# A change to a kernel

A Trainium2 kernel in raw Bass for eight cores. Each change is traced through the code before it is run; then its result is given, and at the end why.

## The inputs

From the reference program:

~~~python
kernel_name = 'mk_decoder_postln_d2_seqx_r8_21abf2'
~~~

The reference program's inputs, by name, type and shape, before any split over the cores:

~~~text
x: float32 [2, 512, 128]
ctx_768: float32 [2, 77, 96]
mask_1x1xSxS2_bk0: bool [1, 1, 512, 77]
L0_attn_ln_g: float32 [128]
L0_attn_ln_b: float32 [128]
L0_attn_Wq: float32 [128, 128]
L0_attn_bq: float32 [128]
L0_attn_Wk: float32 [128, 128]
L0_attn_bk: float32 [128]
L0_attn_Wv: float32 [128, 128]
L0_attn_bv: float32 [128]
L0_attn_Wo: float32 [128, 128]
L0_attn_bo: float32 [128]
L0_xattn_ln_gamma: float32 [128]
L0_xattn_ln_beta: float32 [128]
L0_xattn_Wq: float32 [128, 1024]
L0_xattn_Wkv: float32 [96, 2048]
L0_xattn_Wo: float32 [1024, 128]
L0_xattn_bo: float32 [128]
L0_ffn_shared_w1: float32 [512, 128]
L0_ffn_shared_b1: float32 [512]
L0_ffn_shared_w2: float32 [128, 512]
L0_ffn_shared_b2: float32 [128]
L0_ffn_router_w: float32 [8, 128]
L0_ffn_router_b: float32 [8]
L0_ffn_spec_w1: float32 [8, 512, 128]
L0_ffn_spec_b1: float32 [8, 512]
L0_ffn_spec_w2: float32 [8, 128, 512]
L0_ffn_spec_b2: float32 [8, 128]
L1_attn_ln_w: float32 [128]
L1_attn_ln_b: float32 [128]
L1_attn_Wq: float32 [128, 128]
L1_attn_Wk: float32 [128, 128]
L1_attn_Wv: float32 [128, 256]
L1_attn_Wb: float32 [128, 4]
L1_attn_o_norm_w: float32 [64]
L1_attn_Wo: float32 [256, 128]
L1_xattn_Wq: float32 [128, 128]
L1_xattn_bq: float32 [128]
L1_xattn_Wk: float32 [96, 128]
L1_xattn_bk: float32 [128]
L1_xattn_Wv: float32 [96, 128]
L1_xattn_bv: float32 [128]
L1_xattn_Wo: float32 [128, 128]
L1_xattn_bo: float32 [128]
L1_xattn_ln_gamma: float32 [128]
L1_xattn_ln_beta: float32 [128]
L1_ffn_gate_w: float32 [8, 128]
L1_ffn_expert_gate: float32 [8, 352, 128]
L1_ffn_expert_up: float32 [8, 352, 128]
L1_ffn_expert_down: float32 [8, 128, 352]
L1_ffn_shared_gate: float32 [352, 128]
L1_ffn_shared_up: float32 [352, 128]
L1_ffn_shared_down: float32 [128, 352]
~~~

## The kernel

This version passes the check below. Parts that the changes do not touch are left out, as marked.

~~~python
import numpy as np
import concourse.bass as bass
from concourse import mybir
from contextlib import ExitStack
FP = mybir.dt.float32
U32 = mybir.dt.uint32
I32 = mybir.dt.int32
U8 = mybir.dt.uint8
F16 = mybir.dt.float16
BF16 = mybir.dt.bfloat16
ALU = mybir.AluOpType
ACT = mybir.ActivationFunctionType
AX = mybir.AxisListType
CORES = 8
P = 128
B, S, D = 2, 512, 128
HT = S // P
OT = HT - 1
# ... lines 19 to 25 left out
E = 8
# ... lines 27 to 32 left out
GH, GK, GV = 4, 32, 64
CH = 32
HB = CH // 2
CT = P // CH
NC = S // CH
NM = HT * GH
EH = 16
EP = EH * CTX
EK = (EP + P - 1) // P
# ... lines 42 to 46 left out
KQ = HT + 1
KB = GH * GK + GH
W = (28, 2, 4, 14, 8, 22, 4, 1, 19, 3, 3, 12, 8, 3, 17, 3, 0, 5, 6, 0, 3, 2, 4, 4, 3)
XS, WS, HS = 2.0 ** 10, 2.0 ** 6, 2.0 ** 4
# ... lines 51 to 63 left out
TABS = [("head8", 128), ("low_incl", CH), ("low16", CH), ("ehead", EH),
# ... lines 65 to 70 left out
TTOT = _o
def program(nc, a):
    ctx = ExitStack()
    with ctx:
        def sb(name, shape, dt=FP):
            return ctx.enter_context(nc.sbuf_tensor(name, shape, dt))
        def sem(name):
            return ctx.enter_context(nc.semaphore(name))
        ps = ctx.enter_context(nc.psum_tensor("ps", [P, 8, 512], FP))
        ident = sb("ident", [P, P])
        tabs = sb("tabs", [P, TTOT])
# ... lines 82 to 102 left out
        def tab(n):
            return tabs[:, TOFF[n][0]:TOFF[n][0] + TOFF[n][1]]
# ... lines 105 to 116 left out
        sm = sb("sm", [P, 512])
        idx = sb("idx", [P, HT, 8], U32)
        comb = sb("comb", [P, HT, E])
        wscale = sb("wscale", [P, 1])
# ... lines 121 to 126 stand in the diff
            def __init__(self, room, at, size):
                self.at, self.room, self.size = at, room, size
            def __call__(self, *dims):
                n = int(np.prod(dims))
                v = self.room[:, self.at:self.at + n]
                self.at += n
# ... lines 133 to 137 left out
        FW = GU + C1 * D
        FROOM = NE * FW
        FSLOTS = 5
        ARENA = FROOM + 8064 + FSLOTS * FW
        arena = sb("arena", [P, ARENA])
        cut = Carve(arena, 0, ARENA)
# ... lines 144 to 147 left out
        cut = Carve(arena, 0, ARENA)
# ... lines 149 to 154 left out
        b_vo = cut(XK, P)
        b_pT = cut(XK, P)
        b_end = cut.at
        fw = arena[:, 0:FROOM].bitcast(F16).rearrange("p (s e f) -> p s e f", s=2, e=NE)
        cut = Carve(arena, FROOM, ARENA)
        hp = cut(2 * 2 * C0 * 512 // 2).bitcast(F16).rearrange("p (a s c n) -> p a s c n", a=2, s=2, n=512)
# ... lines 161 to 173 stand in the diff
        d_osq = d_r.rearrange("p t h w -> p (t h w)")[:, GH * GV:2 * GH * GV]
        d_end = cut.at
        assert max(b_end, d_end) <= ARENA - FSLOTS * FW
        f_stage = Carve(arena, ARENA - FSLOTS * FW, ARENA)(FSLOTS, FW)
        cut = Carve(arena, max(b_end, FROOM + 4096), ARENA - FSLOTS * FW)
# ... lines 179 to 185 stand in the diff
        assert cut.at <= INV_T[1]
        inv_a, inv_x = wx[:, 2048:2048 + HB * CH], wx[:, 3072:3072 + HB * CH]
        inv_back = inv_a.rearrange("p (j a m) -> p a m j", a=2, m=NM)
# ... lines 189 to 195 stand in the diff
        e_sq = sb("e_sq", [CTX, 128])
        VG = [(k, min(k + 3, EK)) for k in range(0, EK, 3)]
        FS = 4
        f_hid = flat[:, 0:FS * C1 * P].rearrange("p (a c n) -> p a c n", a=FS, c=C1)
        f_hp = flat[:, FS * C1 * P:2 * FS * C1 * P].bitcast(F16).rearrange("p (a s c n) -> p a s c n", a=FS, s=2, c=C1)
        f_xs = flat[:, 3072:3072 + P].bitcast(F16).rearrange("p (s n) -> p s n", s=2)
        c_stage = [flat[:, 2 * F0 * k:2 * F0 * (k + 1)] for k in range(4)] + [f_stage[:, k, 0:2 * F0] for k in range(FSLOTS)]
        sems = {}
        def s(name):
            if name not in sems:
                sems[name] = sem(name)
            return sems[name]
# ... lines 208 to 235 left out
        def need(eng, *names):
            for n in names:
                if n in LATER_NAMES:
                    eng.wait_ge(s("in_later"), 16 * len(LATER))
                elif n in BEHIND_NAMES:
                    eng.wait_ge(s("in_behind"), 16 * len(BEHIND))
                else:
                    eng.wait_ge(s("in_" + n), 16)
# ... lines 244 to 260 left out
        def c_high_done(eng, e):
            eng.wait_ge(s("c_whigh"), HIGH_ORDER.index(e) + 1)
# ... lines 263 to 279 left out
        def r_l(which):
            return sm[:, 64:64 + RTILES[which] * E].rearrange("p (t e) -> p t e", e=E)
        def r_e(which):
            return sm[:, 160:160 + RTILES[which] * E].rearrange("p (t e) -> p t e", e=E)
        beta = sm[:, 128:128 + NM]
# ... lines 285 to 296 stand in the diff
        def _(sp):
            for name, dst, src in LOADS:
                sp.dma_start(dst, src).then_inc(s("in_" + name), 16)
            for e in range(NE):
# ... lines 301 to 314 left out
            sp.dma_start(a["out"], res[:, OT, :]).then_inc(s("stored"), 16)
            sp.wait_ge(s("stored"), 16)
        @block.gpsimd
        def _(pool):
            nc.gpsimd.memset(wscale[:, :], WS).then_inc(s("w_scale"), 1)
            nc.gpsimd.memset(minus_half[:, :], -0.5).then_inc(s("w_scale"), 1)
            nc.gpsimd.memset(plus_half[:, :], 0.5).then_inc(s("w_scale"), 1)
            nc.gpsimd.memset(b_kT, 0.0).then_inc(s("b_zero"), 1)
            nc.gpsimd.memset(b_vT, 0.0).then_inc(s("b_zero"), 1)
            pool.wait_ge(s("w_scale"), 3)
            roots = [0]
            def root(n, v, y, rows=P):
                pool.wait_ge(s("v_ready"), roots[0] + 1)
                roots[0] += 1
                nc.gpsimd.tensor_tensor(y, v, minus_half[0:rows, 0:1].to_broadcast([rows, n]), ALU.pow).then_inc(
                    s("v_root"), 1)
            def weigh(u):
                pool.wait_ge(s("b_rs"), u + 1)
                nc.gpsimd.tensor_tensor(unit(u), unit(u), per_head(u, B_RS).unsqueeze(2).to_broadcast([P, UH, CTX]),
                                        ALU.mult).then_inc(s("b_prob"), 1)
            def c_scale(e):
                c_high_done(pool, e)
                stage = c_stage[e]
                nc.gpsimd.tensor_tensor(stage, stage, wscale[:, 0:1].to_broadcast([P, 2 * F0]), ALU.mult).then_inc(
                    s("c_scaled"), 1)
            def c_low_part(e):
                pool.wait_ge(s("c_scaled"), e - BY_DVE + 1)
                nc.gpsimd.tensor_tensor(cw[:, 1, e, :], c_stage[e], cw[:, 0, e, :],
                                        ALU.subtract).then_inc(s("c_split_pool"), 1)
            for at in range(2):
                root(HT, rt[:, 0, HT * at:HT * at + HT], rt[:, 2, HT * at:HT * at + HT])
            for u in range(UNITS):
                weigh(u)
                if 1 <= u <= 2 * (NE - BY_DVE):
                    (c_scale if u % 2 else c_low_part)(BY_DVE + (u - 1) // 2)
            root(1, K_SQ, K_ROOT, CTX)
            pool.wait_ge(s("c_acc"), NE)
# ... lines 352 to 363 stand in the diff
            need(pool, "wdo", "cols")
            nc.gpsimd.tensor_tensor(wdo[:, :, :], wdo[:, :, :],
                                    col("d_on").unsqueeze(1).to_broadcast([P, 2, 128]), ALU.mult).then_inc(
                s("d_wdo"), 1)
            pool.wait_ge(s("e_side"), 1)
# ... lines 369 to 373 left out
            for n, (k0, k1) in enumerate(VG):
                pool.wait_ge(s("e_side"), n + 2)
                nc.gpsimd.tensor_tensor(e_vb[:, k0:k1, :], e_vb[:, k0:k1, :], vm[:, k0:k1, :],
                                        ALU.mult).then_inc(s("e_vb"), 1)
            for e in range(BY_DVE_F, NE):
                pool.wait_ge(s("f_scaled"), e - BY_DVE_F + 1)
                nc.gpsimd.tensor_tensor(fw[:, 1, e, :], f_stage[:, e % FSLOTS, :], fw[:, 0, e, :],
                                        ALU.subtract).then_inc(s("f_split_pool"), 1)
# ... lines 382 to 384 left out
            for g in range(NE - 1):
                pool.wait_ge(s("f_high"), g + 1)
                nc.gpsimd.tensor_tensor(f_hp[:, g % FS, 1], f_hid[:, g % FS], f_hp[:, g % FS, 0],
                                        ALU.subtract).then_inc(s("f_low"), 1)
            root(1, V_ONE, Y_ONE)
        @block.scalar
        def _(act):
# ... lines 392 to 400 left out
            def high_c(e):
                act.wait_ge(s("in_stage%d" % e), 16)
                nc.scalar.activation(cw[:, 0, e, :], c_stage[e], ACT.Copy, scale=WS).then_inc(
                    s("c_whigh"), 1)
            def high_f(e):
                act.wait_ge(s("in_stage%d" % (len(c_stage) - FSLOTS + e % FSLOTS)), 16 * (e // FSLOTS + 2))
                nc.scalar.activation(fw[:, 0, e, :], f_stage[:, e % FSLOTS, :], ACT.Copy, scale=WS).then_inc(
                    s("f_whigh"), 1)
            def scale_f(e):
                act.wait_ge(s("f_whigh"), e + 1)
                stage = f_stage[:, e % FSLOTS, :]
                nc.scalar.activation(stage, stage, ACT.Copy, scale=WS).then_inc(s("f_scaled"), 1)
            def table(func):
                nc.scalar.activation(unused[:, :], wscale[:, :], func)
            act.wait_ge(s("w_scale"), 1)
# ... lines 416 to 486 left out
            def split_x(which, w, dst):
                use = (F, H)[which]
                act.wait_ge(s("turned"), use + 1)
                nc.scalar.activation(dst[:, 0, :], ps[:, TURN_BANK[use], 0:w], ACT.Copy, scale=XS).then_inc(
# ... lines 491 to 497 left out
            for g in range(NE):
                if g >= 2:
                    act.wait_ge(s("c_y"), g - 1)
                for c in range(C0 + 1):
                    if c < C0:
# ... lines 503 to 505 left out
                        nc.scalar.activation(hid[:, g % 2, c, :], ps[:, c, :], ACT.Gelu_apprx_tanh,
                                             bias=fb1[:, g, c:c + 1], scale=1.0 / (XS * WS)).then_inc(s("c_h"), 1)
                    if c >= 1:
                        act.wait_ge(s("c_h"), C0 * g + c)
                        nc.scalar.activation(hp[:, g % 2, 0, c - 1, :], hid[:, g % 2, c - 1, :], ACT.Copy,
                                             scale=HS).then_inc(s("c_high"), 1)
                if g == 0:
                    act.wait_ge(s("r_gap"), 1)
                    r_gap = sm[:, 300:300 + HT]
                    nc.scalar.activation(r_gap, r_gap, ACT.Tanh, scale=0.5).then_inc(s("r_tanh"), 1)
                if g == 1:
                    act.wait_ge(s("c_combT_ps"), 1)
                    nc.scalar.activation(combT[:, :], ps[0:E, 6, :], ACT.Copy, scale=WS * HS).then_inc(
# ... lines 519 to 529 left out
            for b in range(2):
                act.wait_ge(s("d_k_ps"), b + 1)
                nc.scalar.activation(d_raw[:, 2 * b:2 * b + 2, :], keys[:, b, :, 0:GH * GK], ACT.Silu).then_inc(
                    s("d_silu"), 1)
            nc.scalar.activation(beta.rearrange("p (b t h) -> p b t h", b=2, t=2), keys[:, :, :, GH * GK:KB], ACT.Tanh,
                                 scale=0.5).then_inc(s("d_tanh"), 1)
            act.wait_ge(s("d_silu"), 2)
            nc.scalar.activation(d_sq[:, 2:HT, :], d_raw[:, 2:HT, :], ACT.Square).then_inc(s("d_sq"), 1)
            act.wait_ge(s("d_turn_ps"), 2)
            nc.scalar.activation(d_T[:, 0, 2 * P:S], ps[:, 6, 0:2 * P], ACT.Copy).then_inc(s("d_turn"), 1)
            act.wait_ge(s("d_q_ps"), 1)
            nc.scalar.activation(d_raw[:, HT, :], ps[:, 6, 3 * P:S], ACT.Silu).then_inc(s("d_silu"), 1)
            act.wait_ge(s("d_silu"), 3)
            nc.scalar.activation(d_sq[:, HT, :], d_raw[:, HT, :], ACT.Square).then_inc(s("d_sq"), 1)
            act.wait_ge(s("d_turn_ps"), 3)
            nc.scalar.activation(d_T[:, 2, P * OT:S], ps[:, 7, 3 * P:S], ACT.Copy).then_inc(s("d_turn"), 1)
# ... lines 546 to 554 stand in the diff
            act.wait_ge(s("d_p_ps"), 1)
            nc.scalar.activation(d_P, ps[:, 0:GH, P * OT + 2 * CH:P * OT + 3 * CH], ACT.Copy).then_inc(s("d_pt"), 1)
            act.wait_ge(s("e_side_ps"), 1)
            nc.scalar.activation(e_k1[:, :], ps[:, 7, 256:256 + CTX], ACT.Copy).then_inc(s("e_side"), 1)
            for n, (k0, k1) in enumerate(VG):
                act.wait_ge(s("e_side_ps"), n + 2)
                nc.scalar.activation(e_vb[:, k0:k1, :],
                                     ps[:, 4 + n % 2, 0:144 * (k1 - k0)].rearrange("p (k n) -> p k n", n=144),
                                     ACT.Copy).then_inc(s("e_side"), 1)
            act.wait_ge(s("d_root"), 1)
            act.wait_ge(s("d_vsilu"), 1)
            for t in range(HT):
# ... lines 567 to 590 stand in the diff
                    act.wait_ge(s("d_on"), 1)
                nc.scalar.activation(d_osq.rearrange("p (h w) -> p h w", h=GH)[:, 2 * w:2 * w + 2],
                                     ps[:, 2 * w:2 * w + 2, GV:2 * GV], ACT.Square).then_inc(s("d_osq"), 1)
            act.wait_ge(s("d_oT_ps"), 1)
# ... lines 595 to 600 stand in the diff
            act.wait_ge(s("e_q_ps"), 1)
            nc.scalar.activation(e_q, ps[:, 2, 0:P], ACT.Copy).then_inc(s("e_q"), 1)
            for k in range(0, EK, 4):
                w = min(4, EK - k)
# ... lines 605 to 609 left out
            nc.scalar.activation(e_oT, ps[:, 7, 0:P], ACT.Copy).then_inc(s("e_oT"), 1)
            split_x(1, P, f_xs)
            def f_high(g):
# ... lines 613 to 615 left out
                nc.scalar.activation(f_hp[:, g % FS, 0], f_hid[:, g % FS], ACT.Copy).then_inc(s("f_high"), 1)
            for g in range(NE):
# ... lines 618 to 620 left out
                nc.scalar.activation(f_hid[:, g % FS].rearrange("p c n -> p (c n)"), ps[:, 2 + 2 * (g % 2), 0:C1 * P],
                                     ACT.Silu, scale=1.0 / (XS * WS)).then_inc(s("f_silu"), 1)
                if g == 0:
                    act.wait_ge(s("r_shift"), 1)
                    nc.scalar.activation(r_e(1), r_e(1), ACT.Tanh, scale=0.5).then_inc(s("r_tanh"), 1)
# ... lines 626 to 629 left out
        def _(dve):
            done = [0]
            def link(ins, between=None):
                done[0] += 1
                ins.then_inc(s("dve_chain"), 1)
                at = done[0]
                if between:
                    between()
                dve.wait_ge(s("dve_chain"), at)
# ... lines 639 to 722 left out
            def which_ones(n, L, between=None):
                top, at = r_top(n), sm[:, 352:352 + n * E].rearrange("p (t e) -> p t e", e=E)
# ... lines 725 to 750 left out
            def route_by_gap():
                at = which_ones(HT, r_l(0))
# ... lines 753 to 757 left out
            def route(eps, beside):
# ... lines 759 to 763 left out
                at = which_ones(1, L, beside[0])
# ... lines 765 to 855 left out
            def low_x(which, w, dst):
                dve.wait_ge(s("x_high"), which + 1)
                nc.vector.scalar_tensor_tensor(dst[:, 1, :], ps[:, TURN_BANK[(F, H)[which]], 0:w], XS, dst[:, 0, :],
                                               ALU.mult, ALU.subtract).then_inc(s("x_low"), 1)
# ... lines 860 to 868 left out
            def c_low(g):
                for c in range(C0):
                    dve.wait_ge(s("c_high"), C0 * g + c + 1)
                    nc.vector.scalar_tensor_tensor(hp[:, g % 2, 1, c, :], hid[:, g % 2, c, :], HS,
                                                   hp[:, g % 2, 0, c, :], ALU.mult,
                                                   ALU.subtract).then_inc(s("c_low"), 1)
            def split_f(e):
                dve.wait_ge(s("f_whigh"), e + 1)
                nc.vector.scalar_tensor_tensor(fw[:, 1, e, :], f_stage[:, e % FSLOTS, :], WS, fw[:, 0, e, :], ALU.mult,
                                               ALU.subtract).then_inc(s("f_split"), 1)
# ... lines 879 to 905 left out
                    e_keys()
                if g == 6:
                    e_keys_scaled()
            norm_twice(pre, res, z)
# ... lines 910 to 916 stand in the diff
            nc.vector.tensor_copy(d_T[:, 0, 0:2 * P], ps[:, 7, 0:2 * P]).then_inc(s("d_turn"), 1)
            b3 = beta.rearrange("p (t h) -> p t h", t=HT)
            dve.wait_ge(s("d_tanh"), 1)
            need(dve, "valid")
            link(nc.vector.tensor_scalar(beta, beta, 0.5, 0.5, ALU.mult, ALU.add))
            nc.vector.tensor_tensor(b3, b3, valid[:, :].unsqueeze(2).to_broadcast([P, HT, GH]), ALU.mult)
            dve.wait_ge(s("d_sq"), 1)
# ... lines 924 to 926 left out
            for half in range(2):
                nc.vector.scalar_tensor_tensor(
                    d_pair[:, half], beta.rearrange("p (t h) -> p h t", t=HT), half_of[:, half:half + 1],
                    k_inv.rearrange("p (t h) -> p h t", t=HT), ALU.mult, ALU.mult).then_inc(s("d_pair"), 1)
            dve.wait_ge(s("d_pair"), 2)
# ... lines 932 to 943 left out
            dve.wait_ge(s("d_zero"), 2)
# ... lines 945 to 947 left out
            def at(room, off, *dims):
# ... lines 949 to 952 left out
            for sz in (2, 4, 8):
# ... lines 954 to 956 left out
                for second in range(2):
                    todo, off = [], 0
                    for p0 in range(0, sz, w):
                        if second:
                            ni, nk, nj = w, sz, p0 + w
                            left = "x", sz * (CH + 1) + CH * p0, CH, 0, 1, step
                            right = "t", 0, 0, 1, sz, sz * sz
                            out = at("x", sz * CH + CH * p0, (step, g), (CH, ni), (1, nk))
                        else:
                            ni, nk, nj = sz, w, sz - p0
                            left = "a", sz * CH + p0, CH, 0, 1, step
                            right = "x", (CH + 1) * p0, 0, 1, CH, step
# ... lines 969 to 978 left out
                        todo.append((out, at("p", off, (nj, g * ni * nk), (1, nj))))
                        off += g * ni * nk * nj
                    link(ins)
                    for out, prod in todo:
                        ins = nc.vector.tensor_reduce(out, prod, AX.X, ALU.add, negate=bool(second))
# ... lines 984 to 1007 stand in the diff
                if n == 0:
                    ins = nc.vector.tensor_copy(d_S[:, 1, :], step)
                else:
                    ins = nc.vector.tensor_tensor(d_S[:, n + 1, :], step, d_S[:, n, :], ALU.add)
# ... lines 1012 to 1018 stand in the diff
                if w == 0:
                    dve.wait_ge(s("d_osq"), 1)
                nc.vector.tensor_copy(d_o.rearrange("p (h w) -> p h w", h=GH)[:, 2 * w:2 * w + 2],
                                      ps[:, 2 * w:2 * w + 2, GV:2 * GV]).then_inc(s("d_on"), 1)
# ... lines 1023 to 1034 left out
            nc.vector.tensor_tensor(pre[:, OT, :], qp, row("e_bo"), ALU.add).then_inc(s("e_base"), 1)
# ... lines 1036 to 1039 left out
            nc.vector.tensor_tensor(e_o.rearrange("p (h d) -> p h d", h=EH),
                                    ps[:, 6, 0:128].rearrange("p (h d) -> p h d", h=EH),
                                    den.unsqueeze(2).to_broadcast([P, EH, D // EH]), ALU.mult).then_inc(s("e_o"), 1)
# ... lines 1043 to 1054 left out
            def f_acc(g):
                dve.wait_ge(s("f_y"), g + 1)
                gather(g, 6 + g % 2, (OT,), 1.0 / (WS * HS)).then_inc(s("f_acc"), 1)
# ... lines 1058 to 1078 left out
        def _(pe):
# ... lines 1080 to 1085 left out
            def keep_warm(n, bank, w=512, at=0, start=True):
                for _ in range(n):
                    mm(ps[:, bank, at:at + w], warm[:, 0:128], warm[:, 0:w], start=start, stop=True,
                       skip_group_check=not start)
# ... lines 1090 to 1156 left out
            def b_scores(u):
# ... lines 1158 to 1165 left out
                for b in range(2):
                    bank = 2 * (u % 2) + b
                    o = UC * CTX * (2 * half + b)
                    mm(ps[:, bank, 0:UC * CTX], ident_b[:, :],
                       mask_b[:, t, :].unsqueeze(1).to_broadcast([P, UC, CTX]), start=True, stop=False,
                       skip_group_check=True)
# ... lines 1172 to 1248 left out
            def c_out(g):
                if g >= 2:
                    pe.wait_ge(s("c_acc"), g - 1)
                for c in range(C0):
                    pe.wait_ge(s("c_low"), C0 * g + c + 1)
                    for t in range(HT):
                        for i, (p, q) in enumerate(PASSES):
                            ins = mm(ps[:, 4 + g % 2, 128 * t:128 * t + 128],
# ... lines 1257 to 1259 left out
                                     skip_group_check=True)
# ... lines 1261 to 1290 left out
            mm(ps[:, 6, 3 * P:S], xT[:, P * OT:S], wd[:, KB:KB + P], start=True, stop=True).then_inc(s("d_q_ps"), 1)
# ... lines 1292 to 1308 left out
            nc.tensor.transpose(ps[:, 7, 3 * P:S], d_raw[:, HT, :], ident[:, :]).then_inc(s("d_turn_ps"), 1)
            pe.wait_ge(s("d_tanh"), 1)
            for t in range(HT):
                ins = mm(ps[:, 4 + t // 2, 256 * (t % 2):256 * (t % 2) + 256], xT[:, 128 * t:128 * t + 128],
# ... lines 1313 to 1319 stand in the diff
                    n = P * OT + CH * c
                    ins = mm(ps[CH * c:CH * c + CH, h, P * OT + 2 * CH:P * OT + 3 * CH], d_T[q, 0, n:n + CH],
                             d_T[q, 2, n:n + CH], start=True, stop=True, tile_position=(GK * h, CH * c))
            ins.then_inc(s("d_p_ps"), 1)
            keep_warm(W[19], 3)
            nc.tensor.transpose(ps[:, 7, 256:256 + CTX], e_kv[:, 0:128], ident[0:CTX, 0:CTX]).then_inc(
                s("e_side_ps"), 1)
            pe.wait_ge(s("d_vsilu"), 1)
            for n, (k0, k1) in enumerate(VG):
                if n >= 2:
                    pe.wait_ge(s("e_side"), n)
                for k in range(k0, k1):
                    ins = mm(ps[:, 4 + n % 2, 144 * (k - k0):144 * (k - k0) + 144],
# ... lines 1333 to 1380 stand in the diff
                    for h in range(GH):
                        k = slice(GK * h, GK * h + GK)
                        ins = mm(ps[CH * c:CH * c + CH, h, GV * w:GV * w + GV], side[k, :], d_S[k, n, :],
                                 start=(w == 0), stop=(w == 0), tile_position=(GK * h, CH * c),
# ... lines 1385 to 1419 stand in the diff
            pe.wait_ge(s("d_on"), 2)
            for w in range(2):
                ins = nc.tensor.transpose(ps[:, 5, 128 * w:128 * w + 128], d_o[:, 128 * w:128 * w + 128], ident[:, :])
            ins.then_inc(s("d_oT_ps"), 1)
            keep_warm(W[10], 6)
# ... lines 1425 to 1440 left out
            nc.tensor.transpose(ps[:, 2, 0:P], e_qs, ident[:, :]).then_inc(s("e_q_ps"), 1)
# ... lines 1442 to 1450 left out
            pe.wait_ge(s("e_vb"), len(VG))
# ... lines 1452 to 1458 left out
            nc.tensor.transpose(ps[:, 7, 0:P], e_o, ident[:, :]).then_inc(s("e_oT_ps"), 1)
# ... lines 1460 to 1498 left out
def tables():
# ... lines 1500 to 1512 left out
    tabs = np.concatenate([np.asarray(t[n], np.float32) for n, _ in TABS], 1)
    spread = (np.arange(CTX)[:, None] == r[None, :] % CTX) & (r[None, :] < EP)
    return tabs, spread.astype(np.float32)
def kernel(**inputs):
# ... lines 1517 to 1519 left out
    tabs, spread = tables()
# ... lines 1521 to 1528 left out
    same = {
        "ident": np.eye(P, dtype=np.float32), "tabs": tabs, "spread": spread,
        "cols": np.stack([i[n] for n in ("L0_attn_ln_g", "L0_attn_ln_b", "L0_attn_bq", "L0_attn_bv",
                                         "L0_xattn_ln_gamma", "L0_xattn_ln_beta", "L1_attn_ln_w", "L1_attn_ln_b")]
                         + [cat([i["L1_attn_o_norm_w"]] * (P // GV))], 1),
        "rows": cat([i["L0_attn_bo"], i["L0_xattn_bo"], i["L0_ffn_shared_b2"], i["L1_xattn_bq"],
# ... lines 1535 to 1555 left out
    for core in range(CORES):
        b, own = divmod(core, HT)
        after = P * (own + 1)
# ... lines 1559 to 1563 left out
    same = {k: np.ascontiguousarray(v) for k, v in same.items()}
# ... lines 1565 to 1572 left out
~~~

## The check

Each version is built for the chip and then run in the instruction-level simulator with its race detector on. The run must end, and the outputs must be finite and agree with the reference within bounds. A version can fail by a data race, a semaphore race, a deadlock, NaN or inf, wrong values, a read of memory that it has not written, or a refusal by the build. The simulator fills memory that was never written with NaN and refuses most reads of bytes that still belong to an earlier tile.

## Change 1, to the kernel above

~~~diff
--- before.py
+++ after.py
@@ -121,6 +121,8 @@
         unused = sb("unused", [P, 1])
         minus_half = sb("minus_half", [P, 1])
         plus_half = sb("plus_half", [P, 1])
+        parity = sb("parity", [P, 2])
+        low_par = sb("low_par", [P, 2])
         warm = sb("warm", [P, 512], F16)
         combT = sb("combT", [E, S])
         class Carve:
@@ -161,13 +163,12 @@
         cut = Carve(arena, FROOM, ARENA)
         d_raw = cut(KQ, GH * GK)
         d_kq = d_raw.rearrange("p t (h k) -> p t h k", h=GH)
-        d_vb = arena[:, cut.at:cut.at + HT * GH * 96].rearrange("p (t n) -> p t n", t=HT)
+        d_vb = cut(HT, GH * 96)
         d_v = cut(HT, GH, GV)
-        cut(HT * GH * (96 - GV))
         d_r = cut(HT, GH, GV + GK)
-        d_u = cut(HT, GH, GV)
-        d_sq = d_u.rearrange("p t h w -> p (t h w)")[:, 0:KQ * GH * GK].rearrange("p (t n) -> p t n", t=KQ)
-        d_w = cut(HT, GH * GK)
+        d_uw = cut(HT, GH, GV + GK)
+        d_sq = d_uw.rearrange("p t h w -> p (t h w)")[:, 0:KQ * GH * GK].rearrange("p (t n) -> p t n", t=KQ)
+        d_wo = cut(GH, GK)
         d_S = cut(NC, GV)
         d_P = cut(GH, CH)
         d_o = d_r.rearrange("p t h w -> p (t h w)")[:, 0:GH * GV]
@@ -179,7 +180,7 @@
         xs = cut(S).bitcast(F16).rearrange("p (s n) -> p s n", s=2)
         flat = hid[:, :, :, :].rearrange("p a c n -> p (a c n)")
         cut = Carve(cwf, 0, NE * 2 * F0)
-        d_m, d_X = cut(CT, HT * GK), cut(NM, CH)
+        d_m, d_X = cut(NC, GK), cut(NM, 2 * CH)
         e_kT, e_vb, e_pT = cut(EK * P), cut(EK, 144), cut(EK, P)
         e_qs, e_q, e_o, e_oT = cut(D), cut(P), cut(D), cut(P)
         INV_A, INV_X, INV_T = (wx, 2048), (wx, 3072), (cwf, NE * 2 * F0 - 256)
@@ -189,7 +190,7 @@
         d_T = wx[:, 0:3 * S].rearrange("p (w n) -> p w n", w=3)
         d_wT = wx[:, 3 * S:3 * S + P]
         d_g = flat[:, 0:HT * GH * 96].rearrange("p (t n) -> p t n", t=HT)
-        d_L = flat[:, 2048:2048 + NM * CH].rearrange("p (m j) -> p m j", j=CH)
+        d_L = flat[:, 2048:2048 + 2 * NM * CH].rearrange("p (m j) -> p m j", j=2 * CH)
         d_oT = wx[:, 3 * S + P:3 * S + 3 * P].rearrange("p (w n) -> p w n", w=2)
         e_kv = sb("e_kv", [CTX, 272])
         e_k1 = sb("e_k1", [P, CTX])
@@ -285,12 +286,14 @@
         half_of = sm[:, 480:482]
         d_pair = sm[:, 192:224].rearrange("p (a h t) -> p a h t", a=2, h=GH)
         d_row = sm[:, 224:256]
+        d_four = sm[:, 288:352].rearrange("p (q a m) -> p q a m", q=2, a=2)
         k_sq, k_inv, k_root = (rt[:, k, 0:NM] for k in range(3))
         q_sq = rt[:, 1, 48:48 + GH]
         K_SQ, K_ROOT = rt[0:CTX, 1, 32:33], rt[0:CTX, 1, 36:37]
         V_ONE, Y_ONE = rt[:, 0, 32:33], rt[:, 0, 36:37]
-        SB = (4, 5, 6, 7)
-        AHEAD = 4
+        SB = (6, 7, 5)
+        AHEAD = 3
+        R2_BANK = (4, 5, 4, 4)
         EARLY = 6
         block = ctx.enter_context(nc.Block())
         @block.sync
@@ -352,12 +355,16 @@
             nc.gpsimd.memset(inv_x[:, :], 0.0).then_inc(s("d_zero"), 1)
             pool.wait_ge(s("d_zero"), 1)
             nc.gpsimd.memset(inv_x[:, 0:HB * CH:CH + 1], 1.0).then_inc(s("d_zero"), 1)
-            nc.gpsimd.memset(d_L[:, :, 0:HB], 0.0)
+            nc.gpsimd.memset(d_L, 0.0)
             nc.gpsimd.memset(e_kT[:, EP:EK * P], 0.0).then_inc(s("d_zero"), 1)
             pool.wait_ge(s("d_pair"), 2)
             nc.gpsimd.tensor_tensor(k_root, k_sq, plus_half[:, 0:1].to_broadcast([P, NM]), ALU.pow).then_inc(
                 s("d_root"), 1)
-            pool.wait_ge(s("d_inv"), 1)
+            pair = sm[:, 192:224].rearrange("p (a m) -> p a m", a=2)
+            nc.gpsimd.tensor_tensor(d_four, pair.unsqueeze(1).to_broadcast([P, 2, 2, NM]),
+                                    parity[:, :].unsqueeze(2).unsqueeze(3).to_broadcast([P, 2, 2, NM]),
+                                    ALU.mult).then_inc(s("d_four"), 1)
+            pool.wait_ge(s("d_half"), HT)
             pool.wait_ge(s("d_pt"), 1)
             nc.gpsimd.tensor_tensor(d_P, d_P, tab("low_incl").unsqueeze(1).to_broadcast([P, GH, CH]),
                                     ALU.mult).then_inc(s("d_causal"), 1)
@@ -546,9 +553,12 @@
             nc.scalar.activation(d_r[:, :, :, GV:96], d_kq[:, 0:HT], ACT.Copy)
             act.wait_ge(s("d_ab"), 1)
             need(act, "tabs")
-            nc.scalar.activation(d_L.rearrange("p (h t) i -> p h t i", h=GH)[:, :, :, HB:CH],
-                                 ps[:, 0:GH, :].rearrange("p h (t j) -> p h t j", t=HT)[:, :, :, HB:CH],
-                                 ACT.Copy, scale=tab("low16")[:, CH - 1:CH]).then_inc(s("d_lower"), 1)
+            act.wait_ge(s("d_zero"), 3)
+            act.wait_ge(s("d_pair"), 2)
+            for w in range(2):
+                nc.scalar.activation(d_L.rearrange("p (h t) i -> p h t i", h=GH)[:, :, :, CH * w + HB:CH * w + CH],
+                                     ps[:, 0:GH, :].rearrange("p h (t j) -> p h t j", t=HT)[:, :, :, HB:CH],
+                                     ACT.Copy, scale=low_par[:, w:w + 1]).then_inc(s("d_lower"), 1)
             act.wait_ge(s("d_v_ps"), 1)
             nc.scalar.activation(d_v.rearrange("p (a t) h w -> p a (t h w)", a=2), ps[:, 4:6, :], ACT.Silu).then_inc(
                 s("d_vsilu"), 1)
@@ -567,24 +577,51 @@
                 for h in range(GH):
                     ins = nc.scalar.activation(d_r[:, t, h, 0:GV], d_v[:, t, h, :], ACT.Copy,
                                                scale=k_root[:, GH * t + h:GH * t + h + 1])
-            ins.then_inc(s("d_r"), 1)
-            for t in range(2):
+                ins.then_inc(s("d_r"), 1)
+            def first(t):
                 act.wait_ge(s("d_first_ps"), t + 1)
                 nc.scalar.activation(d_vb[:, t, :], ps[:, t, 0:GH * 96], ACT.Copy).then_inc(s("d_first_act"), 1)
-            for t in range(2):
+            def taken(t):
                 act.wait_ge(s("d_taken_ps"), t + 1)
-                nc.scalar.activation(d_g[:, t, :], ps[:, 4 + t, 0:GH * 96], ACT.Copy).then_inc(s("d_taken_act"), 1)
-            act.wait_ge(s("d_uw_ps"), 2)
-            uw = ps[:, 0:2, 0:GH * 96].rearrange("p t (h w) -> p t h w", h=GH)
-            nc.scalar.activation(d_w[:, 0:2, :].rearrange("p t (h k) -> p t h k", h=GH), uw[:, :, :, GV:96], ACT.Copy)
-            nc.scalar.activation(d_u[:, 0:2], uw[:, :, :, 0:GV], ACT.Copy).then_inc(s("d_uw"), 1)
+                nc.scalar.activation(d_g[:, t, :], ps[:, R2_BANK[t], 0:GH * 96], ACT.Copy).then_inc(s("d_taken_act"), 1)
+            def solved(t):
+                act.wait_ge(s("d_uw_ps"), t + 1)
+                nc.scalar.activation(d_uw[:, t].rearrange("p h w -> p (h w)"), ps[:, t, 0:GH * 96],
+                                     ACT.Copy).then_inc(s("d_uw"), 1)
+            def transition(n):
+                act.wait_ge(s("d_mt"), n)
+                nc.scalar.activation(d_m[:, n, :], ps[:, (n + 1) % 2, 384:384 + GK], ACT.Copy, scale=-1.0).then_inc(
+                    s("d_m"), 1)
+            first(1)
+            taken(1)
+            first(2)
+            solved(1)
+            transition(1)
+            transition(2)
+            taken(2)
+            transition(3)
+            transition(4)
+            first(3)
+            transition(5)
+            solved(2)
+            transition(6)
+            transition(7)
+            taken(3)
+            transition(8)
+            transition(9)
+            transition(10)
+            solved(3)
+            nc.scalar.activation(d_wo, ps[:, OT, 0:GH * 96].rearrange("p (h w) -> p h w", h=GH)[:, :, GV:96],
+                                 ACT.Copy).then_inc(s("d_uw"), 1)
+            transition(11)
             act.wait_ge(s("d_wT_ps"), 1)
-            nc.scalar.activation(d_wT, ps[:, 4, 0:P], ACT.Copy).then_inc(s("d_wT"), 1)
-            act.wait_ge(s("d_mt"), 1)
-            nc.scalar.activation(d_m[:, 0:2, :], ps[:, 0:2, 0:HT * GK], ACT.Copy, scale=-1.0).then_inc(s("d_m"), 1)
-            for e in (7, 8):
-                high_f(e)
-                scale_f(e)
+            nc.scalar.activation(d_wT, ps[:, OT, 0:P], ACT.Copy).then_inc(s("d_wT"), 1)
+            transition(12)
+            high_f(7)
+            transition(13)
+            transition(14)
+            scale_f(7)
+            high_f(8)
             act.wait_ge(s("d_o_ps"), 1)
             for w in range(2):
                 if w == 1:
@@ -595,6 +632,7 @@
             nc.scalar.activation(d_oT, ps[:, 5, 0:2 * P].rearrange("p (w n) -> p w n", w=2), ACT.Copy).then_inc(
                 s("d_oT"), 1)
             table(ACT.Exp)
+            scale_f(8)
             turn(EX, w=P)
             act.wait_ge(s("e_qt_ps"), 1)
             nc.scalar.activation(z[:, 0, :], ps[:, 1, 0:P], ACT.Square, accum_out=rt[:, 0, 48:49]).then_inc(s("e_qsq"), 1)
@@ -910,7 +948,10 @@
             nc.vector.tensor_tensor(pre[:, OT, :], res[:, OT, :], res[:, OT, :], ALU.add)
             low = tab("low16")[:, CH - 1:CH]
             nc.vector.tensor_scalar(half_of[:, 0:1], low, -1.0, None, ALU.mult)
-            link(nc.vector.tensor_scalar(half_of[:, 1:2], low, 1.0, None, ALU.add))
+            nc.vector.tensor_scalar(half_of[:, 1:2], low, 1.0, None, ALU.add)
+            link(nc.vector.tensor_reduce(parity[:, :], ident[:, :].rearrange("p (c q k) -> p q c k", q=2, k=CH),
+                                         AX.XY, ALU.add))
+            link(nc.vector.tensor_tensor(low_par[:, :], parity[:, :], low.to_broadcast([P, 2]), ALU.mult))
             dve.wait_ge(s("d_silu"), 1)
             link(nc.vector.tensor_tensor(d_sq[:, 0:2, :], d_raw[:, 0:2, :], d_raw[:, 0:2, :], ALU.mult))
             dve.wait_ge(s("d_turn_ps"), 1)
@@ -984,24 +1025,29 @@
                     link(ins)
             nc.vector.transpose(inv_a, at("x", 0, (CH, HB), (0, 2), (1, HB))).then_inc(s("d_inv"), 1)
             dve.wait_ge(s("d_inv"), 1)
-            nc.vector.tensor_tensor(d_X.rearrange("p m (a j) -> p a m j", a=2), inv_back,
-                                    sm[:, 192:224].rearrange("p (a m) -> p a m", a=2).unsqueeze(3).to_broadcast(
-                                        [P, 2, NM, HB]), ALU.mult).then_inc(s("d_half"), 1)
+            dve.wait_ge(s("d_four"), 1)
+            def scaled(t):
+                for a in range(2):
+                    ins = nc.vector.tensor_tensor(
+                        d_X.rearrange("p (h t) (q a j) -> p t a h q j", t=HT, q=2, a=2)[:, t, a],
+                        inv_back.rearrange("p a (h t) j -> p t a h j", t=HT)[:, t, a].unsqueeze(2).to_broadcast(
+                            [P, GH, 2, HB]),
+                        d_four.rearrange("p q a (h t) -> p t a h q", t=HT)[:, t, a].unsqueeze(3).to_broadcast(
+                            [P, GH, 2, HB]), ALU.mult)
+                ins.then_inc(s("d_half"), 1)
+            scaled(0)
+            scaled(1)
+            scaled(2)
+            dve.wait_ge(s("d_first_ps"), 1)
+            nc.vector.tensor_copy(d_vb[:, 0, :], ps[:, 0, 0:GH * 96]).then_inc(s("d_tile0"), 1)
+            scaled(3)
             dve.wait_ge(s("d_sq"), 2)
             link(nc.vector.tensor_reduce(q_sq, d_sq[:, HT, :].rearrange("p (h k) -> p h k", k=GK), AX.X, ALU.add))
             link(nc.vector.tensor_scalar(q_sq, q_sq, 1e-6, 1e-5 * GK, ALU.add, ALU.mult))
-            for t in range(2, HT):
-                dve.wait_ge(s("d_first_ps"), t + 1)
-                nc.vector.tensor_copy(d_vb[:, t, :], ps[:, t, 0:GH * 96]).then_inc(s("d_first_dve"), 1)
-            for t in range(2, HT):
-                dve.wait_ge(s("d_taken_ps"), t + 1)
-                nc.vector.tensor_copy(d_g[:, t, :], ps[:, 4 + t, 0:GH * 96]).then_inc(s("d_taken_dve"), 1)
-            dve.wait_ge(s("d_uw_ps"), HT)
-            uw = ps[:, 2:HT, 0:GH * 96].rearrange("p t (h w) -> p t h w", h=GH)
-            nc.vector.tensor_copy(d_w[:, 2:HT, :].rearrange("p t (h k) -> p t h k", h=GH), uw[:, :, :, GV:96])
-            nc.vector.tensor_copy(d_u[:, 2:HT], uw[:, :, :, 0:GV]).then_inc(s("d_uw"), 1)
-            dve.wait_ge(s("d_mt"), 1)
-            nc.vector.tensor_scalar(d_m[:, 2:CT, :], ps[:, 2:CT, 0:HT * GK], -1.0, None, ALU.mult).then_inc(s("d_m"), 1)
+            dve.wait_ge(s("d_taken_ps"), 1)
+            nc.vector.tensor_copy(d_g[:, 0, :], ps[:, R2_BANK[0], 0:GH * 96]).then_inc(s("d_tile0"), 1)
+            dve.wait_ge(s("d_uw_ps"), 1)
+            nc.vector.tensor_copy(d_uw[:, 0].rearrange("p h w -> p (h w)"), ps[:, 0, 0:GH * 96]).then_inc(s("d_tile0"), 1)
             for n in range(NC - 1):
                 step = ps[:, SB[n % len(SB)], GV * (n // len(SB)):GV * (n // len(SB)) + GV]
                 dve.wait_ge(s("d_step"), n + 1)
@@ -1012,7 +1058,7 @@
                 ins.then_inc(s("d_state"), 1)
                 dve.wait_ge(s("d_state"), n + 1)
             dve.wait_ge(s("d_ws"), 1)
-            nc.vector.tensor_tensor(d_u[:, OT], d_u[:, OT], ps[:, 0:GH, 0:GV], ALU.subtract).then_inc(s("d_u"), 1)
+            nc.vector.tensor_tensor(d_uw[:, OT, :, 0:GV], d_uw[:, OT, :, 0:GV], ps[:, 0:GH, 0:GV], ALU.subtract).then_inc(s("d_u"), 1)
             vv, yy = rt[:, 0, 0:GH], rt[:, 2, 0:GH]
             dve.wait_ge(s("d_o_ps"), 1)
             for w in (1, 0):
@@ -1313,7 +1359,7 @@
                          wd[:, KB + P:516], start=True, stop=True)
             ins.then_inc(s("d_v_ps"), 1)
             pe.wait_ge(s("d_turn"), 3)
-            pe.wait_ge(s("d_lower"), 1)
+            pe.wait_ge(s("d_lower"), 2)
             for h in range(GH):
                 q = slice(GK * h, GK * h + GK)
                 for c in range(CT):
@@ -1333,48 +1379,56 @@
                              spread[:, 128 * k:128 * k + 128], e_kv[:, 128:272], start=True, stop=True)
                 ins.then_inc(s("e_side_ps"), 1)
             keep_warm(W[8], 6)
-            pe.wait_ge(s("d_r"), 1)
             pe.wait_ge(s("d_pt"), 1)
-            pe.wait_ge(s("d_half"), 1)
-            pe.wait_ge(s("d_lower"), 1)
-            def in_chunks(out, left, right, start, stop):
-                for h in range(GH):
-                    for c in range(CT):
-                        q = slice(CH * c, CH * c + CH)
+            pe.wait_ge(s("d_lower"), 2)
+            def in_pairs(out, left, right, heads, start, stop):
+                for h in heads:
+                    for c in range(CT // 2):
+                        q = slice(2 * CH * c, 2 * CH * c + 2 * CH)
                         ins = mm(out[q, 96 * h:96 * h + 96], left(h)[q, :], right[q, 96 * h:96 * h + 96],
-                                 start=start(h), stop=stop, tile_position=(CH * c, CH * c), skip_group_check=True)
+                                 start=start(h), stop=stop, tile_position=(2 * CH * c, 2 * CH * c),
+                                 skip_group_check=True)
                 return ins
-            for t in range(HT):
-                in_chunks(ps[:, t, :], lambda h: d_X[:, HT * h + t, :], d_r[:, t].rearrange("p h w -> p (h w)"),
-                          lambda h: h == 0, False).then_inc(s("d_first_ps"), 1)
-            pe.wait_ge(s("d_zero"), 3)
-            pe.wait_ge(s("e_side"), len(VG) + 1)
-            for t in range(HT):
-                pe.wait_ge(s("d_first_act" if t < 2 else "d_first_dve"), t % 2 + 1)
-                in_chunks(ps[:, 4 + t, :], lambda h: d_L[:, HT * h + t, :], d_vb[:, t, :],
-                          lambda h: True, True).then_inc(s("d_taken_ps"), 1)
-            for t in range(HT):
-                pe.wait_ge(s("d_taken_act" if t < 2 else "d_taken_dve"), t % 2 + 1)
-                in_chunks(ps[:, t, :], lambda h: d_X[:, HT * h + t, :], d_g[:, t, :],
-                          lambda h: False, True).then_inc(s("d_uw_ps"), 1)
-            keep_warm(W[17], 7)
-            pe.wait_ge(s("d_uw"), 2)
-            nc.tensor.transpose(ps[:, 4, 0:128], d_w[:, OT, :], ident[:, :]).then_inc(s("d_wT_ps"), 1)
-            for c in range(CT):
-                q = slice(CH * c, CH * c + CH)
-                for t in range(HT):
-                    for h in range(GH):
-                        ins = mm(ps[GK * h:GK * h + GK, c, GK * t:GK * t + GK], d_w[q, t, GK * h:GK * h + GK],
-                                 d_kq[q, t, h, :], start=True, stop=True, tile_position=(CH * c, GK * h))
-            ins.then_inc(s("d_mt"), 1)
+            EACH, LOW, HIGH = range(GH), range(GH // 2), range(GH // 2, GH)
+            def first(t, heads=EACH):
+                pe.wait_ge(s("d_r"), t + 1)
+                pe.wait_ge(s("d_half"), t + 1)
+                ins = in_pairs(ps[:, t, :], lambda h: d_X[:, HT * h + t, :], d_r[:, t].rearrange("p h w -> p (h w)"),
+                               heads, lambda h: h == 0, False)
+                if heads[-1] == GH - 1:
+                    ins.then_inc(s("d_first_ps"), 1)
+            def evicted(t, stage):
+                if t == 0:
+                    pe.wait_ge(s("d_tile0"), ("d_first_act", "d_taken_act", "d_uw").index(stage) + 1)
+                else:
+                    pe.wait_ge(s(stage), t)
+            def taken(t, heads=EACH):
+                evicted(t, "d_first_act")
+                ins = in_pairs(ps[:, R2_BANK[t], :], lambda h: d_L[:, HT * h + t, :], d_vb[:, t, :],
+                               heads, lambda h: True, True)
+                if heads[-1] == GH - 1:
+                    ins.then_inc(s("d_taken_ps"), 1)
+            def solved(t, heads=EACH):
+                evicted(t, "d_taken_act")
+                ins = in_pairs(ps[:, t, :], lambda h: d_X[:, HT * h + t, :], d_g[:, t, :],
+                               heads, lambda h: False, True)
+                if heads[-1] == GH - 1:
+                    ins.then_inc(s("d_uw_ps"), 1)
             def d_new(n):
                 t, c = divmod(n, CT)
                 q, o = slice(CH * c, CH * c + CH), GV * (n // len(SB))
                 for h in range(GH):
-                    ins = mm(ps[GK * h:GK * h + GK, SB[n % len(SB)], o:o + GV], d_kq[q, t, h, :], d_u[q, t, h, :],
+                    ins = mm(ps[GK * h:GK * h + GK, SB[n % len(SB)], o:o + GV], d_kq[q, t, h, :], d_uw[q, t, h, 0:GV],
                              start=(n < len(SB)), stop=(n == 0), tile_position=(CH * c, GK * h),
                              skip_group_check=True)
                 return ins
+            def transition(n):
+                t, c = divmod(n, CT)
+                q = slice(CH * c, CH * c + CH)
+                for h in range(GH):
+                    ins = mm(ps[GK * h:GK * h + GK, (n + 1) % 2, 384:384 + GK], d_uw[q, t, h, GV:96],
+                             d_kq[q, t, h, :], start=True, stop=True, tile_position=(CH * c, GK * h))
+                ins.then_inc(s("d_mt"), 1)
             def d_against_state(n):
                 c = n - CT * OT
                 for w, side in enumerate((d_wT[:, CH * c:CH * c + CH], d_T[:, 2, CH * n:CH * n + CH])):
@@ -1385,35 +1439,81 @@
                                  skip_group_check=True)
                 if c == CT - 1:
                     ins.then_inc(s("d_ws"), 1)
-            pe.wait_ge(s("d_wT"), 1)
-            for n in range(AHEAD):
-                ins = d_new(n)
-            ins.then_inc(s("d_step"), 1)
-            keep_warm(W[18], SB[2], 2 * P, 2 * P, False)
-            pe.wait_ge(s("d_m"), 2)
-            for n in range(1, NC - 1):
-                t, c = divmod(n, CT)
+            def d_step(n):
+                pe.wait_ge(s("d_state"), n)
+                pe.wait_ge(s("d_m"), n)
                 o = GV * (n // len(SB))
-                pe.wait_ge(s("d_state"), n)
                 for h in range(GH):
                     k = slice(GK * h, GK * h + GK)
-                    ins = mm(ps[k, SB[n % len(SB)], o:o + GV], d_m[k, c, GK * t:GK * t + GK], d_S[k, n, :],
+                    ins = mm(ps[k, SB[n % len(SB)], o:o + GV], d_m[k, n, :], d_S[k, n, :],
                              start=False, stop=True, tile_position=(GK * h, GK * h), skip_group_check=True)
                 ins.then_inc(s("d_step"), 1)
-                if n + AHEAD - 1 < NC - 1:
-                    d_new(n + AHEAD - 1)
-                if n >= CT * OT:
+            first(0)
+            first(1)
+            first(2, LOW)
+            pe.wait_ge(s("d_zero"), 3)
+            pe.wait_ge(s("e_side"), len(VG) + 1)
+            taken(0)
+            taken(1)
+            first(2, HIGH)
+            solved(0)
+            solved(1)
+            taken(2, LOW)
+            evicted(0, "d_uw")
+            d_new(0).then_inc(s("d_step"), 1)
+            d_new(1)
+            transition(1)
+            d_new(2)
+            evicted(1, "d_uw")
+            transition(2)
+            taken(2, HIGH)
+            def rest_of_slot(n):
+                if n == 1:
+                    first(3, LOW)
+                elif n == 2:
+                    first(3, HIGH)
+                elif n == 3:
+                    solved(2)
+                elif n == 4:
+                    taken(3, LOW)
+                elif n == 5:
+                    taken(3, HIGH)
+                elif n == 6:
+                    keep_warm(W[18], 2, 2 * P)
+                elif n == 7:
+                    solved(3, LOW)
+                elif n == 8:
+                    solved(3, HIGH)
+                elif n == 10:
+                    pe.wait_ge(s("d_uw"), OT + 1)
+                    nc.tensor.transpose(ps[:, OT, 0:P], d_wo.rearrange("p h k -> p (h k)"), ident[:, :]).then_inc(
+                        s("d_wT_ps"), 1)
+                if n >= 9:
+                    keep_warm(W[9] if n < CT * OT else W[21], 4, 2 * P)
+            for n in range(1, NC - 1):
+                d_step(n)
+                if n + 2 < NC - 1:
+                    if (n + 2) % CT == 0:
+                        evicted((n + 2) // CT, "d_uw")
+                    d_new(n + 2)
+                    transition(n + 2)
+                elif n == CT * OT + 1:
+                    pe.wait_ge(s("d_m"), NC - 2)
+                    pe.wait_ge(s("d_wT"), 1)
+                    d_against_state(n - 1)
                     d_against_state(n)
-                keep_warm(W[9] if n < CT * OT else W[21], SB[(n + 2) % len(SB)], 2 * P, 2 * P, False)
+                else:
+                    d_against_state(n)
+                rest_of_slot(n)
             pe.wait_ge(s("d_state"), NC - 1)
             d_against_state(NC - 1)
-            keep_warm(W[20], SB[1])
+            keep_warm(W[20], 4)
             pe.wait_ge(s("d_causal"), 1)
             pe.wait_ge(s("d_u"), 1)
             for h in range(GH):
                 for c in range(CT):
                     q = slice(CH * c, CH * c + CH)
-                    ins = mm(ps[q, h, GV:2 * GV], d_P[q, h, :], d_u[q, OT, h, :], start=False, stop=True,
+                    ins = mm(ps[q, h, GV:2 * GV], d_P[q, h, :], d_uw[q, OT, h, 0:GV], start=False, stop=True,
                              tile_position=(CH * c, CH * c), skip_group_check=True)
             ins.then_inc(s("d_o_ps"), 1)
             keep_warm(W[13], 6)
~~~

### Trace

1. Hunks in order.
 - New `parity`, `low_par` [P,2].
 - Arena: `d_vb` and `d_v` no longer overlap; `d_uw` replaces `d_u`/`d_w`; `d_sq` overlays `d_uw`; new `d_wo`.
 - `cwf`: `d_m` per chunk, `d_X` twice as wide. `d_L` doubles inside `flat`.
 - `d_four` in `sm[288:352]`; `SB = (6, 7, 5)`, `R2_BANK = (4, 5, 4, 4)`.
 - Pool: full `d_L` memset, `d_four`, wait on `d_half` 4.
 - ACT: two `d_lower`, per-tile `d_r`, interleaved evictions (banks 0-5), `scale_f(8)` moved later.
 - DVE: parity, `scaled(t)`, `d_tile0` copies, `d_uw` subtract.
 - PE: paired 64-row tiles, `transition(n)` in banks 0/1 columns 384:416, slot schedule, `keep_warm` in banks 2 and 4.

2. Space. From FROOM: `d_raw` 640, `d_vb` 1536, `d_v` 1024, `d_r` 1536, `d_uw` 1536, `d_wo` 128, `d_S` 1024, `d_P` 128, total 7552 floats. The room holds 8064, so it fits with 512 floats (2 KiB) spare. `d_L` covers `flat[2048:3072]`, clear of `d_g` (0:1536) and ending where `f_xs` starts. `d_four` is 2*2*16 = 64 floats. `cwf` grows by 512 floats under an assert; CTX is left out, but even CTX = 128 gives 512+1024+400*16+512 = 8448. `INV_T[1]` is 8960 if `NE` is 9 (implied by `high_f(8)`) and `2*F0` is 1024.

3. Does `d_sq` get overwritten while live? `d_sq[:, HT, :]` is floats 512:640; `d_uw[:, 1]` is 384:768. ACT writes the latter in `solved(1)` while DVE reads the former for `q_sq`. ACT waits `d_uw_ps` 2; PE reaches that only after `solved(0)` waited `d_tile0` 2; DVE increments that after the linked `q_sq` reduction. The overlap is real but ordered. The other `d_sq` rows feed `k_inv`, finished before `d_pair`.

4. Block-diagonal algebra. `ident` split as (c q k) and reduced over c,k gives `parity[p,q]` = 1 exactly when chunk parity is q. `d_four` = pair*parity, so `d_X[p, m, 32q+16a+j]` is zero off the matching chunk. `scaled(t)` operands are all [P, 4, 2, 16], with m = HT*h+t as PE reads it. `d_L` gets columns 32w+16:32w+32 scaled by `low_par[:, w]`, the rest zero. A 64-row tile therefore gives the two 32-row products. No NaN times zero arises: `d_r`, `d_vb` and `d_g` are written in full before use.

5. Who writes the new operands first? `parity` and `low_par` are linked on DVE before `d_pair`; Pool and ACT both wait `d_pair` 2. ACT waits `d_zero` 3, incremented by the `e_kT` memset behind the `d_L` memset. Each Q7 core takes instructions in FIFO order, and completion needs all eight, so the earlier memset has landed. DVE waits `d_four` before `scaled`. The new DVE read of `ident` follows PE results that used it.

6. Does the second `d_lower` read race? PE now waits 2 at both places. DVE lines 932-943, which form the inverse input, are left out; nothing printed has DVE wait on `d_lower`.

7. PE start, by hand. `first(0)` needs `d_r` 1, `d_half` 1; `first(1)` needs 2 and 2; `first(2, LOW)` needs 3 and 3. DVE issues `scaled(0..2)` before waiting on `d_first_ps` 1, so no cycle. `taken(0)` waits `d_tile0` 1, `taken(1)` waits `d_first_act` 1. `first(2, HIGH)` brings `d_first_ps` to 3. `solved(0)` waits `d_tile0` 2, `solved(1)` waits `d_taken_act` 1. `taken(2, LOW)` waits `d_first_act` 2, which ACT gives after `taken(1)`. Bank 4 was released by DVE (`d_tile0` 2), bank 5 by ACT. `evicted(0, "d_uw")` is `d_tile0` 3, then `d_new(0..2)` and `transition(1)`. `transition(2)` waits `d_uw` 1; ACT issues `solved(1)` first. No cycle.

8. Are written bits kept for `solved`, which uses no start? `first` starts only at h = 0; later heads find clear bits and overwrite. The first `transition` in bank 0 or 1 follows that tile's eviction. Banks 2 and 3 get nothing between `first` and `solved`. Split halves do not restart: HIGH has no h = 0. In `taken`, each head is complete in one matmul, so clearing bits again loses no data.

9. State ring. Step n uses bank `SB[n % 3]`, last offset 64*4 = 256. Slot n waits `d_state` n, then `d_new(n+2)` writes the bank of step n-1, already read. Slot 1: `d_new(3)` in bank 6 after step 0 was copied. Slot 12: `d_new(14)` in bank 5, step 11 done. Starts at n = 0,1,2 clear each quadrant; later columns overwrite, then `d_step` accumulates. The old warmers in these banks are gone.

10. Transitions. `transition(n+2)` reuses the bank of n, and `d_step(n)` waited `d_m` n. `d_mt` reaches 14 and ACT drains 1..14 in order. Slot 3: ACT has `transition(5)` before `solved(2)`, whose PE part ends slot 3. Slot 6 needs `d_m` 6, behind `solved(2)` only; `evicted(2, "d_uw")` waits 2 before `d_new(8)` and before `keep_warm` in bank 2. Slot 7: `solved(3, LOW)` waits `d_taken_act` 3, available since `taken(3)` ended in slot 5. Slot 8 needs `d_m` 8, issued by ACT before `solved(3)`. Slot 10 needs `d_m` 10, also before `solved(3)`; then `d_uw` 3 and 4 and the transpose. Slot 11 needs `d_m` 11, before ACT's wait on `d_wT_ps`. Slot 12 needs 12, right after it.

11. Could `high_f(7)`, ahead of `transition(13)`, hang the chain? Its stage reload needs an earlier split to free the slot. The before code had ACT pass it ahead of `d_osq`, while DVE's printed run from the state loop to the wait on `d_osq` has no split, so the freeing split is not behind the chain on DVE. Pool's path to its first three splits waits on nothing after `transition(13)`. `scale_f(8)` sits behind `d_oT_ps`, which needs `d_on` 2; both printed `d_on` copies need no Pool result later than `d_causal`.

12. Tail. Slot 13 waits `d_m` 14 and `d_wT`, releasing banks 0, 1, 3; bank 2 was released at slot 6. `d_against_state(12)` and `(13)` read `d_S` 12 and 13, covered by `d_state` 13. Slot 14 and the final call cover 14 and 15, and `d_ws` fires at c = 3. Warmers in bank 4 start at slot 9, after the last ACT read there (`d_taken_act` 3). The DVE subtraction follows `d_ws`, hence all PE reads of `d_uw[:, OT]`.

13. Cross-engine bank sharing. The Trainium skill's PSUM page makes any two engines on one bank and quadrant collide, reads included. DVE reads banks 0, 4, then 5-7; from its `first(1)` on, ACT reads bank 0 only after `d_tile0` 3 and bank 4 only after `d_tile0` 2. PE writes during those reads go to other banks.

14. Weighing: counts, bits, banks and cross-queue waits all close. The riskiest new access is ACT writing `d_uw[:, 1]` over `d_sq[:, HT]`, closed by `evicted(t, "d_taken_act")` in `solved(0)` after DVE's linked reduction. The residual risk is in left-out lines, chiefly the DVE read of the `d_ab` banks. The forecast is a pass.

Verdict before the run: it passes the check (chance of passing: 84 in 100).

### Result

The version passed the check. It also gave the right result on a Trainium2 chip.

## Why change 1 passed

A near version failed with a data race:

~~~text
RaceCondition: Serialization hazard (Pool instruction with Q7 core 2 writing SBUF partitions 32-47 then Pool instruction with Q7 core 0 writing SBUF partitions 32-47): the earlier instruction is Pool instruction #10 and engine Pool is only synchronized with Pool instructions through #8 when the current instruction issues; two Q7 cores both reading, or both writing, the same 16 SBUF partitions at the same time can corrupt data and hang the Pool engine (seen on trn2 hardware). Make the Pool engine wait for the earlier instruction's completion before it issues the current one.
Earlier instruction:
[cut]
~~~

From that version to this one:

~~~diff
--- before.py
+++ after.py
@@ -323,10 +323,7 @@
             nc.gpsimd.memset(minus_half[:, :], -0.5).then_inc(s("w_scale"), 1)
             nc.gpsimd.memset(plus_half[:, :], 0.5).then_inc(s("w_scale"), 1)
-            nc.gpsimd.memset(parity[:, :], 0.0).then_inc(s("w_scale"), 1)
             nc.gpsimd.memset(b_kT, 0.0).then_inc(s("b_zero"), 1)
             nc.gpsimd.memset(b_vT, 0.0).then_inc(s("b_zero"), 1)
-            pool.wait_ge(s("w_scale"), 4)
-            for c in range(CT):
-                nc.gpsimd.memset(parity[CH * c:CH * c + CH, c % 2:c % 2 + 1], 1.0).then_inc(s("w_scale"), 1)
+            pool.wait_ge(s("w_scale"), 3)
             roots = [0]
             def root(n, v, y, rows=P):
@@ -355,7 +352,4 @@
                     (c_scale if u % 2 else c_low_part)(BY_DVE + (u - 1) // 2)
             root(1, K_SQ, K_ROOT, CTX)
-            need(pool, "tabs")
-            pool.wait_ge(s("w_scale"), 4 + CT)
-            nc.gpsimd.tensor_tensor(low_par[:, :], parity[:, :], tab("low16")[:, CH - 1:CH].to_broadcast([P, 2]), ALU.mult)
             pool.wait_ge(s("c_acc"), NE)
             nc.gpsimd.memset(inv_x[:, :], 0.0).then_inc(s("d_zero"), 1)
@@ -561,4 +555,5 @@
             need(act, "tabs")
             act.wait_ge(s("d_zero"), 3)
+            act.wait_ge(s("d_pair"), 2)
             for w in range(2):
                 nc.scalar.activation(d_L.rearrange("p (h t) i -> p h t i", h=GH)[:, :, :, CH * w + HB:CH * w + CH],
@@ -954,5 +949,8 @@
             low = tab("low16")[:, CH - 1:CH]
             nc.vector.tensor_scalar(half_of[:, 0:1], low, -1.0, None, ALU.mult)
-            link(nc.vector.tensor_scalar(half_of[:, 1:2], low, 1.0, None, ALU.add))
+            nc.vector.tensor_scalar(half_of[:, 1:2], low, 1.0, None, ALU.add)
+            link(nc.vector.tensor_reduce(parity[:, :], ident[:, :].rearrange("p (c q k) -> p q c k", q=2, k=CH),
+                                         AX.XY, ALU.add))
+            link(nc.vector.tensor_tensor(low_par[:, :], parity[:, :], low.to_broadcast([P, 2]), ALU.mult))
             dve.wait_ge(s("d_silu"), 1)
             link(nc.vector.tensor_tensor(d_sq[:, 0:2, :], d_raw[:, 0:2, :], d_raw[:, 0:2, :], ALU.mult))
~~~

The near version built `parity` on Pool. A full memset of `parity` came first, then the memsets of `b_kT` and `b_vT`, which count on `b_zero`. After a single `pool.wait_ge(s("w_scale"), 4)` came one memset per chunk on `parity[CH * c:CH * c + CH, ...]`. Q7 cores are counted from the operand's start partition. Partitions 32-47 therefore belong to core 2 in an operand that starts at 0, and to core 0 in one that starts at 32.

The message names exactly that pair, core 2 and then core 0 writing 32-47, with Pool synchronized only through instruction #8 while #10 was outstanding. The writer through core 0 is the c = 1 chunk memset, which starts at partition 32. The earlier instruction's text is cut, but the printed queue leaves only the memsets of `b_kT` and `b_vT`. The wait for `w_scale` 4 covers the full memset of `parity` and the three before it, and the c = 0 memset does not reach partition 32. The numbers fit `b_vT` as #10, two instructions after the `parity` memset. The rule that decides the case comes from the message: Pool must wait for the earlier instruction's completion before it issues one that gives the same 16 partitions to another core, where both read or both write them.

The passing version drops these chunk memsets, and no printed Pool write in it starts at partition 32. `parity` comes from `nc.vector.tensor_reduce(parity[:, :], ident[:, :]...` inside `link`, and `low_par` from the linked multiply after it. Both are finished before DVE signals `d_pair`. The Pool read for `d_four` and the ACT read of `low_par` each stand behind a wait for `d_pair` 2.

The trace in hindsight. The forecast was right. Step 5 decided it: `parity` and `low_par` are linked on DVE, and both readers wait for `d_pair` 2. The trace did not consider the hazard of two Q7 cores on the same 16 partitions, which the near version met. It only used the order within one core for the `d_L` memset.

Step 13 is incomplete in "DVE reads banks 0, 4, then 5-7": DVE also reads banks 0 to 3 afterwards, for the `d_uw` subtract and `d_on`. Step 12 goes too far in "all PE reads of `d_uw[:, OT]`": the last matmuls with `d_P` read it after the subtraction, behind a wait for `d_u` 1. Only the earlier reads are covered by `d_ws`.

Steps 2, 6 and 11 leaned on left-out lines. The pass settles the `d_ab` doubt for the simulator.

To carry over. When a change adds Pool instructions on a partition slice that does not start at 0, count the Q7 cores from each operand's start and check that Pool waits for the completion of every earlier instruction that gave those 16 partitions to another core, where both read or both write them.
